# A change to a kernel

A Trainium2 kernel in raw Bass. Each change is traced through the code before it is run; then its result is given, and at the end why.

## The inputs

From the reference program:

~~~python
kernel_name = 'mk_xattn_ffn_d2_seqx_r8_44d623'
~~~

The reference program's inputs, by name, type and shape:

~~~text
x: float32 [32, 128, 128]
ctx_1024: float32 [32, 120, 128]
L0_xattn_fm_w: float32 [8, 8]
L0_xattn_fm_b: float32 [8]
L0_xattn_fc_w: float32 [128, 256]
L0_xattn_fc_b: float32 [128]
L0_ffn_w_red: float32 [128, 16]
L0_ffn_wg: float32 [8, 16]
L0_ffn_w1: float32 [8, 128, 512]
L0_ffn_b1: float32 [8, 512]
L0_ffn_w2: float32 [8, 512, 128]
L0_ffn_b2: float32 [8, 128]
L1_xattn_ln_g: float32 [128]
L1_xattn_ln_b: float32 [128]
L1_xattn_cln_g: float32 [128]
L1_xattn_cln_b: float32 [128]
L1_xattn_Wq: float32 [128, 1024]
L1_xattn_Wkv: float32 [128, 128]
L1_xattn_Wo: float32 [1024, 128]
L1_xattn_Wff1: float32 [128, 1024]
L1_xattn_Wff2: float32 [512, 128]
L1_ffn_router_w: float32 [8, 128]
L1_ffn_w1: float32 [8, 128, 512]
L1_ffn_w2: float32 [8, 512, 128]
~~~

## The kernel

This version passes the check below. Parts that the changes do not touch are left out, as marked.

~~~python
from contextlib import ExitStack
import concourse.bass as bass
# ... lines 3 to 8 stand in the diff
ACT = mybir.ActivationFunctionType
AX = mybir.AxisListType.X
B = 32
S = 128
D = 128
C = 120
H = 16
E = 8
F = 512
FC = F // 128
G = 4
# ... lines 20 to 25 stand in the diff
REGION = B * S + 128
DUMMY = E * REGION
PADS = E + E - 1
NT0 = B + E - 1
NT1 = 2 * B + E - 1
# ... lines 31 to 34 left out
K_EOFF = K_IOTA8 + E
K_PART = K_EOFF + E
K_TILE = K_PART + 1
# ... lines 38 to 44 stand in the diff
    eng.wait_ge(sem, n)
def steps(eng, begin, first, last, end, unroll, body):
# ... lines 47 to 53 left out
def alone(eng, tick, *waits):
    if all(isinstance(n, int) for _, n in waits):
        for sem, n in waits:
            reached(eng, sem, n)
        return
    for sem, n in waits:
        reached(eng, sem, n)
    eng.sem_inc(tick[eng.engine.name], 1)
def at_step(i, n):
    return isinstance(i, int) and i == n
def inside(i, shift, n=B):
    return not isinstance(i, int) or 0 <= i + shift < n
def build(nc, A):
    ctx = ExitStack()
    with ctx:
        def sb(name, shape, dt=F32):
            return ctx.enter_context(nc.sbuf_tensor(name, shape, dt))
        def sem(name):
            return ctx.enter_context(nc.semaphore(name))
        bank = [ctx.enter_context(nc.psum_tensor(f"bank{n}", [128, 512], F32)) for n in range(8)]
        xs = [nc.dram_tensor(f"sorted{n}", (DUMMY + (E - 1) * 128, PITCH), F32, kind="Internal").ap() for n in range(2)]
        ys = [nc.dram_tensor(f"expert_out{n}", ((1 + n) * B * S + PADS * 128, D), F32, kind="Internal").ap()
              for n in range(2)]
        cst = sb("cst", [128, K_N])
        x = sb("x_sb", [S, B, D])
        cx = sb("cx", [C, B, D])
# ... lines 80 to 82 left out
        vbias = sb("vbias", [128, 128])
        fcw = sb("fcw", [128, 2, D])
        fcb = sb("fcb", [128, D])
        wred = sb("wred", [16, D])
        wg = sb("wg", [E, 16])
        wgn = sb("wgn", [E, 16])
        wgT = sb("wgT", [16, E])
# ... lines 90 to 101 stand in the diff
        wo = sb("wo", [128, 8, D])
        wf1 = sb("wf1", [D, 2, F])
        wf2 = sb("wf2", [128, FC, D])
        lnp = sb("lnp", [D, 4])
        identb = sb("identb", [128, 128], BF16)
        trib = sb("trib", [128, 128], BF16)
        oneb = sb("oneb", [128, 128], BF16)
        sel0 = sb("sel0", [128, 4, G * C], BF16)
        sel1 = sb("sel1", [128, 8, C], BF16)
        ident = cst[:, K_ID:K_ID + 128]
        base = sb("base", [128, E])
# ... lines 113 to 122 stand in the diff
        mvc = sb("mvc", [128, 2, 2])
# ... lines 124 to 135 left out
        vz = sb("vz", [128, 128])
# ... lines 137 to 139 left out
        mx = sb("mx", [128, 128], BF16)
        mT = sb("mT", [128, 128], BF16)
        PT = sb("PT", [C, 4, 512])
        rec = sb("rec", [128, H])
        on = sb("on", [128, 1024])
# ... lines 145 to 153 left out
        hot = sb("hot", [128, 3, E], BF16)
        pos = sb("pos", [128, E])
        junk = sb("junk", [128, 8])
        junk2 = sb("junk2", [128, 8])
        slf = sb("slf", [128, 2])
        negm = sb("negm", [128, 1])
# ... lines 160 to 173 stand in the diff
        made_z = sem("made_z")
        with nc.Block() as block:
            @block.sync
            def _(sp):
# ... lines 178 to 205 stand in the diff
                v.tensor_copy(oneb[:], cst[:, K_ONE:K_ONE + 128]).then_inc(made, 1)
                for j in range(4):
                    v.tensor_scalar(sel0[:, j, :], cst[:, K_SEL0:K_SEL0 + G * C], cst[:, K_QUART + j:K_QUART + j + 1],
# ... lines 209 to 243 stand in the diff
            chain = sems["chain"]
            K = sems["K"]
# ... lines 246 to 290 left out
        (xr_stat, xr_rstd, xr_norm, tr_done, tr_out, lg_done, rk_done, chain, gexp) = (sem("a_" + n) for n in (
            "xr_stat", "xr_rstd", "xr_norm", "tr_done", "tr_out", "lg_done", "rk_done", "chain", "gexp"))
        scat = [sem(f"a_scat{p}") for p in range(2)]
# ... lines 294 to 300 stand in the diff
                def body(i, p):
# ... lines 302 to 340 left out
                    if inside(i, 2):
# ... lines 342 to 344 left out
                        pe.transpose(bank[4][:, 0:128], xn[:, p, :], ident)
                        pe.transpose(bank[4][:, 128:128 + C], cn[:, p, :], ident[0:C, 0:C]).then_inc(tf_done, 1)
# ... lines 347 to 352 stand in the diff
                        for c in range(2):
                            mm = pe.matmul(bank[1][:, 0:D], oT[:, 128 * c:128 * c + 128], fcw[:, c, :],
                                           start=(c == 0), stop=(c == 1))
# ... lines 356 to 365 stand in the diff
                        for j in range(4):
                            reached(pe, p_exp, 4 * i + j + 1)
# ... lines 368 to 449 left out
            def _(v):
                def body(i, p):
# ... lines 452 to 460 left out
                    if inside(i, -2):
# ... lines 462 to 464 left out
                        v.tensor_scalar(xr[:, p, 0, 0:D], x[:, bass.ds(i - 2, 1), :].rearrange("p b d -> p (b d)"),
                                        mv1[:, p, 0:1], rst[:, p, 1:2], ALU.subtract, ALU.mult).then_inc(xr_norm, 1)
                    if inside(i, 3):
                        if at_step(i, -3):
# ... lines 469 to 474 stand in the diff
                        alone(v, tick, (x_stat, 2 * (i + 3) + 1))
                        v.bn_aggr(mv[:, q, :], st6[:, 0, :]).then_inc(x_stat, 1)
                    if inside(i, -2):
# ... lines 478 to 513 stand in the diff
            def _(pool):
                def body(i, p):
# ... lines 516 to 520 left out
                    if inside(i, 3):
# ... lines 522 to 527 stand in the diff
                            "p b d -> p (b d)")).then_inc(c_copy, 1)
                        alone(pool, tick, (x_stat, 2 * (i + 3) + 2), (x_norm, i + 2))
# ... lines 530 to 535 stand in the diff
                                           fcb[:], ALU.add).then_inc(xpb_done, 1)
                    if inside(i, -1):
                        alone(pool, tick, (xr_stat, 2 * i))
                        pool.tensor_scalar(rstt[:, 1:2], mv1[:, q, 1:2], EPS, None, ALU.add).then_inc(xr_rstd, 1)
                        pool.wait_ge(xr_rstd, 2 * i - 1)
                        pool.tensor_tensor(rst[:, q, 1:2], rstt[:, 1:2], halves[:, 0:1], ALU.pow).then_inc(xr_rstd, 1)
                    if inside(i, -2):
                        alone(pool, tick, (xr_norm, i - 1))
                        pool.tensor_copy(xr[:, p, 0, D:ROW].bitcast(U32),
                                         cst[:, bass.ds(K_BACK + 2 * (i - 2), 1)]).then_inc(back0, 1)
# ... lines 546 to 548 left out
                steps(pool, -3, 5, 28, B + 1, 2, body)
# ... lines 550 to 557 stand in the diff
                    count = [0]
                    def step(ins):
                        count[0] += 1
# ... lines 561 to 592 stand in the diff
                    else:
                        v.wait_ge(ge, 1)
# ... lines 595 to 623 stand in the diff
            last = NT - 3
# ... lines 625 to 634 stand in the diff
                    def load(t, k):
                        r = sp.value_load(rtab[0:1, bass.ds(t, 1)], min_val=0, max_val=DUMMY + (E - 2) * 128)
                        reached(sp, t_done, t - 3)
                        reached(sp, back_out, t - 3)
                        sp.dma_start(xt[:, k, :], xs[layer][bass.ds(r, 128), 0:ROW]).then_inc(x_in[k], 16)
                    def body(t, k):
                        if at_step(t, -2):
                            load(0, 0)
                            load(1, 1)
                        if inside(t, 4, NT):
                            load(t + 4, k)
                    steps(sp, -2, 5, last - 4, NT, 4, body)
                @block.gpsimd
                def _(pool):
# ... lines 649 to 662 left out
                    for k in range(4):
                        pool.wait_ge(y_out[k], 16 * len(range(k, NT, 4)))
                @block.tensor
                def _(pe):
                    def body(t, k):
                        p = k % 2
# ... lines 669 to 701 stand in the diff
                    def body(t, k):
                        p = k % 2
# ... lines 704 to 749 stand in the diff
        y_in = [sem(f"b_y_in{p}") for p in range(2)]
        (x2_done, x_stat, c_stat, x_rstd, x_norm, c_norm, tf_done, tf_out, q_done, q_out, kv_done, kv_out,
         q_cast) = (sem("b_" + n) for n in (
# ... lines 753 to 760 left out
        (xr_stat, xr_rstd, xr_norm, xr_copy, tr_done, tr_out, lg_done, rk_done, chain) = (sem("b_" + n) for n in (
            "xr_stat", "xr_rstd", "xr_norm", "xr_copy", "tr_done", "tr_out", "lg_done", "rk_done", "chain"))
        K1 = 13
        ROUTE1 = dict(logits=bank[7][:, 0:E], ranks=bank[7][:, 128:128 + E],
                      totals=bank[7][:, 256:256 + E], chain=chain, K=K1)
        with nc.Block() as block:
            @block.sync
            def _(sp):
# ... lines 769 to 779 stand in the diff
                def body(i, p):
# ... lines 781 to 901 left out
            def _(act):
                def body(i, p):
# ... lines 904 to 931 left out
                    if inside(i, 2):
                        act.wait_ge(q_done, 2 * i + 5)
                        act.activation(qf[:, p, 0:512], bank[4][:, :], ACT.Copy).then_inc(q_out, 1)
                        act.wait_ge(kv_done, i + 3)
# ... lines 936 to 943 stand in the diff
            def _(v):
# ... lines 945 to 1031 left out
            def _(pool):
                def body(i, p):
                    q = 1 - p
                    if inside(i, -2):
                        alone(pool, tick, (xr_stat, 2 * (i - 1)))
# ... lines 1037 to 1042 stand in the diff
                        pool.tensor_copy(qb[:, 0, 0:512], qf[:, q, 0:512]).then_inc(q_cast, 1)
# ... lines 1044 to 1062 left out
                                                    xr[:, p, n, :], None).then_inc(scat2[p], 16)
# ... lines 1064 to 1072 stand in the diff
            def load(eng, n, y, row0):
                src = ys[1][row0 + n * CH * S:row0 + (n + 1) * CH * S, :]
                eng.dma_start(y[:, n * CH:(n + 1) * CH, :],
                              src.rearrange("(b s) d -> s b d", s=S)).then_inc(y_in[n], 16)
            @block.scalar
            def _(act):
                for n in range(B // CH):
                    load(act, n, y2, B * S)
            @block.vector
            def _(v):
                for n in range(B // CH):
                    v.wait_ge(y_in[n], 32)
                    for b in range(n * CH, (n + 1) * CH):
                        v.scalar_tensor_tensor(out=x[:, b, :], in0=y1[:, b, :], scalar=gate[:, 0, b:b + 1],
                                               in1=x[:, b, :], op0=ALU.mult, op1=ALU.add).then_inc(first, 1)
                    v.wait_ge(first, (n + 1) * CH)
                    for b in range(n * CH, (n + 1) * CH):
                        v.scalar_tensor_tensor(out=x[:, b, :], in0=y2[:, b, :], scalar=gate[:, 1, b:b + 1],
                                               in1=x[:, b, :], op0=ALU.mult, op1=ALU.add).then_inc(second, 1)
            @block.sync
            def _(sp):
                for n in range(B // CH):
                    load(sp, n, y1, 0)
                for n in range(B // CH):
                    sp.wait_ge(second, (n + 1) * CH)
                    sp.dma_start(A["out"][:, n * CH:(n + 1) * CH, :],
                                 x[:, n * CH:(n + 1) * CH, :]).then_inc(o_store, 16)
                sp.wait_ge(o_store, 16 * (B // CH))
def shape_constants(np):
# ... lines 1102 to 1115 left out
    k[:, K_TILE:K_TILE + NT1 + 1] = np.arange(NT1 + 1)
# ... lines 1117 to 1122 stand in the diff
           L1_xattn_cln_b, L1_xattn_Wq, L1_xattn_Wkv, L1_xattn_Wo, L1_xattn_Wff1, L1_xattn_Wff2,
# ... lines 1124 to 1131 left out
    for h in range(H):
        g, j = divmod(h, 4)
        for s in range(2):
# ... lines 1135 to 1150 stand in the diff
         for k, a in arrays.items()}
    A["out"] = nc.dram_tensor("out_x", (S, B, D), F32, kind="ExternalOutput").ap()
# ... lines 1153 to 1155 left out
~~~

## The check

Each version is built for the chip and then run in the instruction-level simulator with its race detector on. The run must end, and the outputs must be finite and agree with the reference within bounds. A version can fail by a data race, a semaphore race, a deadlock, NaN or inf, wrong values, a read of memory that it has not written, or a refusal by the build. The simulator fills memory that was never written with NaN and refuses most reads of bytes that still belong to an earlier tile.

## Change 1, to the kernel above

~~~diff
--- before.py
+++ after.py
@@ -3,6 +3,7 @@
 from concourse import mybir
 F32 = mybir.dt.float32
 BF16 = mybir.dt.bfloat16
+F16 = mybir.dt.float16
 U32 = mybir.dt.uint32
 I32 = mybir.dt.int32
 ALU = mybir.AluOpType
@@ -20,6 +21,7 @@
 HD0 = 8
 HD1 = 64
 EPS = 1e-5
+FIRST_X = 7
 OFF = -200.0
 ROW = D + 1
 PITCH = 144
@@ -38,7 +40,9 @@
 K_QUART = K_TILE + NT1 + 1
 K_BACK = K_QUART + 4
 K_PAD = K_BACK + 2 * B
-K_N = K_PAD + 2 * PADS
+K_HOT = K_PAD + 2 * PADS
+K_N = K_HOT + E
+WCH = 2 * E * F // B
 def reached(eng, sem, n):
     if isinstance(n, int) and n <= 0:
         return
@@ -90,12 +94,13 @@
         wsq = sb("wsq", [E, 4])
         halves = sb("halves", [128, 2])
         router = [sb(f"router{n}", [D, E]) for n in range(2)]
-        w1 = sb("w1", [D, E, F])
-        w2 = sb("w2", [128, E, FC, D])
-        shared = sb("shared", [128, E * F])
-        kz = shared[:, 0:2 * 4 * G * C].rearrange("p (s j c) -> p s j c", s=2, j=4)
-        b1 = shared[:].rearrange("p (e f) -> p e f", e=E)
-        b2 = sb("b2", [128, E, D])
+        w_hi = sb("w_hi", [128, 2 * E * F], F16)
+        w_lo = sb("w_lo", [128, 2 * E * F], F16)
+        w_new = sb("w_new", [128, 2, WCH])
+        bias = sb("bias", [64, F + D])
+        bias_hl = sb("bias_hl", [64, F + D], F16)
+        hotrow = sb("hotrow", [64, E, 128], F16)
+        kz = sb("kz", [128, 2, 4, G * C])
         wq = sb("wq", [D, 1024])
         wk2 = sb("wk2", [D, 2, HD1])
         wv1 = sb("wv1", [D, HD1])
@@ -113,10 +118,11 @@
         slotp = sb("slotp", [128, 2, 2], U32)
         gsum = sb("gsum", [128, B])
         gate = sb("gate", [128, 2, B])
-        padidx = sb("padidx", [128, E], U32)
+        padrow = sb("padrow", [1, E], I32)
         tcnt = sb("tcnt", [128, 4, E])
         tint = sb("tint", [128, E], I32)
         trow = sb("trow", [1, 3, NT1])
+        trow8 = sb("trow8", [1, NT1, E])
         etab = sb("etab", [1, NT1 + 8], I32)
         rtab = sb("rtab", [1, NT1 + 8], I32)
         mv = sb("mv", [128, 2, 2])
@@ -160,14 +166,17 @@
         yg = sb("yg", [128, 2, D])
         xt = sb("xt", [128, 4, ROW])
         back = sb("back", [128, 4], U32)
-        xtT = sb("xtT", [128, 2, 128])
-        hb = sb("hb", [128, 2, F])
+        xt_hi = sb("xt_hi", [128, 2, 128], F16)
+        xt_lo = sb("xt_lo", [128, 2, 128], F16)
         hg = sb("hg", [128, 2, F])
-        hT = sb("hT", [128, 2, F])
+        hg_hi = sb("hg_hi", [128, 2, F], F16)
+        hg_lo = sb("hg_lo", [128, 2, F], F16)
         yo = sb("yo", [128, 4, D])
-        ld_cst, ld_x0, ld_x, ld_w0, ld_moe0 = (sem(n) for n in ("ld_cst", "ld_x0", "ld_x", "ld_w0", "ld_moe0"))
-        ld_w1, ld_moe1 = sem("ld_w1"), sem("ld_moe1")
+        ld_cst, ld_x0, ld_x, ld_w0 = (sem(n) for n in ("ld_cst", "ld_x0", "ld_x", "ld_w0"))
+        ld_w1 = sem("ld_w1")
         made = sem("made")
+        made_b = sem("made_b")
+        ld_wg, ld_x1, ld_bias, bias_done = sem("ld_wg"), sem("ld_x1"), sem("ld_bias"), sem("bias_done")
         tick = {"DVE": sem("tick_vector"), "Pool": sem("tick_gpsimd")}
         made_p = sem("made_p")
         made_t = sem("made_t")
@@ -178,28 +187,29 @@
                 sp.dma_start(cst[:], A["cst"]).then_inc(ld_cst, 16)
                 sp.dma_start(x[:, 0:2, :], A["x"][:, 0:2, :]).then_inc(ld_x0, 16)
                 sp.dma_start(cx[:, 0:2, :], A["cx"][:, 0:2, :]).then_inc(ld_x0, 16)
-                sp.dma_start(x[:, 2:B, :], A["x"][:, 2:B, :]).then_inc(ld_x, 16)
-                sp.dma_start(cx[:, 2:B, :], A["cx"][:, 2:B, :]).then_inc(ld_x, 16)
-                sp.dma_start(w1[:], A["w1_0"]).then_inc(ld_moe0, 16)
-                sp.dma_start(w2[:], A["w2_0"]).then_inc(ld_moe0, 16)
-                sp.dma_start(b2[:], A["b2"].partition_broadcast(128)).then_inc(ld_moe0, 16)
             @block.scalar
             def _(act):
+                act.dma_start(wg[:], A["wg"]).then_inc(ld_wg, 16)
                 for dst, src in ((wz[:], A["wz"]), (zbias[:], A["zb"]), (vbias[:], A["vb"].partition_broadcast(128)),
-                                 (fcw[:], A["fcw"]), (fcb[:], A["fcb"].partition_broadcast(128)),
-                                 (wred[:], A["wred"]), (wg[:], A["wg"])):
+                                 (wred[:], A["wred"]), (fcw[:], A["fcw"]), (fcb[:], A["fcb"].partition_broadcast(128))):
                     act.dma_start(dst, src).then_inc(ld_w0, 16)
-                for dst, src in ((wq[:], A["wq"]), (wk2[:, 0, :], A["wk"]), (wk2[:, 1, :], A["wk"]), (wv1[:], A["wv"]),
-                                 (wo[:], A["wo"]), (wf1[:], A["wf1"]), (wf2[:], A["wf2"]), (lnp[:], A["lnp"]),
-                                 (router[1][:], A["router"])):
-                    act.dma_start(dst, src).then_inc(ld_w1, 16)
             @block.vector
             def _(v):
                 v.memset(mx[:], 0.0).then_inc(made, 1)
+                v.memset(bias[:], 0.0).then_inc(made_b, 1)
                 v.memset(halves[:, 0:1], -0.5).then_inc(made, 1)
                 v.memset(halves[:, 1:2], 0.5).then_inc(made, 1)
                 v.memset(v0[:, :, :, 16:17], 1.0).then_inc(made, 1)
                 v.memset(v1[:, :, HD1:HD1 + 1], 1.0).then_inc(made, 1)
+                v.wait_ge(ld_wg, 16)
+                v.tensor_tensor_reduce(wgn[:], wg[:], wg[:], 1.0, 0.0, ALU.mult, ALU.add,
+                                       wsq[:, 0:1]).then_inc(made, 1)
+                v.wait_ge(made_p, 1)
+                v.tensor_scalar(wsq[:, 2:3], wsq[:, 1:2], 1e-4, None, ALU.max).then_inc(made, 1)
+                v.wait_ge(made, 7)
+                v.reciprocal(wsq[:, 3:4], wsq[:, 2:3]).then_inc(made, 1)
+                v.wait_ge(made, 8)
+                v.tensor_scalar(wgn[:], wg[:], wsq[:, 3:4], None, ALU.mult).then_inc(made, 1)
                 v.wait_ge(ld_cst, 16)
                 v.tensor_copy(identb[:], ident).then_inc(made, 1)
                 v.tensor_copy(trib[:], cst[:, K_TRI:K_TRI + 128]).then_inc(made, 1)
@@ -209,35 +219,31 @@
                                     None, ALU.mult).then_inc(made, 1)
                 v.tensor_copy(sel1[:].rearrange("p a b -> p (a b)"), cst[:, K_SEL1:K_SEL1 + 8 * C]).then_inc(made, 1)
                 v.tensor_copy(base[:], cst[:, K_EOFF:K_EOFF + E]).then_inc(made, 1)
-                v.wait_ge(ld_w0, 112)
+                v.wait_ge(made_t, 1)
+                v.tensor_copy(wgT[:], bank[0][0:16, 0:E]).then_inc(made, 1)
+                v.wait_ge(ld_w0, 96)
+                v.tensor_copy(hotrow[:], cst[0:64, K_HOT:K_HOT + E].rearrange("p (e o) -> p e o", o=1).broadcast_to(
+                    [64, E, 128])).then_inc(made_b, 1)
                 v.tensor_tensor(wz[:].rearrange("p g c -> p (g c)"), wz[:].rearrange("p g c -> p (g c)"),
                                 cst[:, K_SIGN:K_SIGN + 512], ALU.mult).then_inc(made, 1)
                 v.tensor_tensor(zbias[:], zbias[:], cst[:, K_SCOL:K_SCOL + 1], ALU.mult).then_inc(made, 1)
-                v.wait_ge(made, 16)
+                v.wait_ge(made, 21)
                 v.tensor_copy(wv0[:].rearrange("p (g j e) -> p g j e", g=G, j=4),
                               wz[:].rearrange("p g (j e) -> p g j e", j=4)[:, :, :, 0:HD0]).then_inc(made, 1)
-                v.tensor_tensor_reduce(wgn[:], wg[:], wg[:], 1.0, 0.0, ALU.mult, ALU.add,
-                                       wsq[:, 0:1]).then_inc(made, 1)
-                v.wait_ge(made_p, 1)
-                v.tensor_scalar(wsq[:, 2:3], wsq[:, 1:2], 1e-4, None, ALU.max).then_inc(made, 1)
-                v.wait_ge(made, 19)
-                v.reciprocal(wsq[:, 3:4], wsq[:, 2:3]).then_inc(made, 1)
-                v.wait_ge(made, 20)
-                v.tensor_scalar(wgn[:], wg[:], wsq[:, 3:4], None, ALU.mult).then_inc(made, 1)
-                v.wait_ge(made_t, 1)
-                v.tensor_copy(wgT[:], bank[0][0:16, 0:E]).then_inc(made, 1)
                 v.wait_ge(made_t, 2)
                 v.tensor_copy(router[0][:], bank[1][:, 0:E]).then_inc(made, 1)
             @block.gpsimd
             def _(pool):
-                pool.memset(kz, 0.0).then_inc(made_z, 1)
-                pool.wait_ge(made, 18)
+                pool.wait_ge(made, 6)
                 pool.tensor_tensor(wsq[:, 1:2], wsq[:, 0:1], halves[0:E, 1:2], ALU.pow).then_inc(made_p, 1)
+                pool.memset(kz[:], 0.0).then_inc(made_z, 1)
             @block.tensor
             def _(pe):
-                pe.wait_ge(made, 21)
+                pe.wait_ge(made, 9)
+                pe.wait_ge(ld_cst, 16)
                 pe.transpose(bank[0][0:16, 0:E], wgn[:], ident[0:E, 0:E]).then_inc(made_t, 1)
-                pe.wait_ge(made, 22)
+                pe.wait_ge(ld_w0, 96)
+                pe.wait_ge(made, 19)
                 pe.matmul(bank[1][:, 0:E], wred[:], wgT[:], start=True, stop=True).then_inc(made_t, 1)
         def route(layer, v, p, b, sems, part):
             logits, ranks, totals = sems["logits"], sems["ranks"], sems["totals"]
@@ -294,7 +300,37 @@
         c_copy = sem("a_c_copy")
         back0, back1 = sem("a_back"), sem("b_back")
         ROUTE0 = dict(logits=bank[0][:, 0:E], ranks=bank[2][:, 0:E], totals=bank[2][:, 64:64 + E], chain=chain, K=10)
+        w_in = [[sem(f"w{layer}_in{p}") for p in range(2)] for layer in range(2)]
+        w_split = [sem(f"w{layer}_split") for layer in range(2)]
+        def load_weights(eng, layer):
+            def load(n, p):
+                reached(eng, w_split[layer], 3 * (n - 1))
+                eng.dma_start(w_new[:, p, :], A[f"w12_{layer}"][:, bass.ds(n * WCH, WCH)]).then_inc(w_in[layer][p], 16)
+            load(0, 0)
+            load(1, 1)
+            with eng.Fori(2, B - 1, 2) as n:
+                load(n, 0)
+                load(n + 1, 1)
+        def split_weights(pool, layer, n, p):
+            alone(pool, tick, (w_in[layer][p], 8 * (n - p) + 16))
+            part = bass.ds(n * WCH, WCH)
+            pool.tensor_copy(w_hi[:, part], w_new[:, p, :]).then_inc(w_split[layer], 1)
+            alone(pool, tick, (w_split[layer], 3 * n + 1))
+            pool.tensor_tensor(w_lo[:, part], w_new[:, p, :], w_hi[:, part], ALU.subtract).then_inc(w_split[layer], 2)
         with nc.Block() as block:
+            @block.sync
+            def _(sp):
+                for b0, b1_, ready in ((2, FIRST_X, ld_x1), (FIRST_X, B, ld_x)):
+                    sp.dma_start(x[:, b0:b1_, :], A["x"][:, b0:b1_, :]).then_inc(ready, 16)
+                    sp.dma_start(cx[:, b0:b1_, :], A["cx"][:, b0:b1_, :]).then_inc(ready, 16)
+                for row in (0, 32):
+                    sp.dma_start(bias[row:row + E, 0:F], A["b1"]).then_inc(ld_bias, 16)
+                    sp.dma_start(bias[row:row + E, F:F + D], A["b2"]).then_inc(ld_bias, 16)
+                for dst, src in ((wq[:], A["wq"]), (wk2[:, 0, :], A["wk"]), (wk2[:, 1, :], A["wk"]), (wv1[:], A["wv"]),
+                                 (wo[:], A["wo"]), (wf1[:], A["wf1"]), (wf2[:], A["wf2"]), (lnp[:], A["lnp"]),
+                                 (router[1][:], A["router"])):
+                    sp.dma_start(dst, src).then_inc(ld_w1, 16)
+                load_weights(sp, 0)
             @block.tensor
             def _(pe):
                 mtp = bank[3][:, 0:64].bitcast(BF16)
@@ -347,6 +383,12 @@
                     if inside(i, 0):
                         pv(1)
                         st(3)
+                    if inside(i, -2):
+                        pe.wait_ge(chain, 10 * (i - 2) + 6)
+                        if inside(i, 0):
+                            pe.wait_ge(p_exp, 4 * i + 3)
+                        pe.matmul(ROUTE0["ranks"], trib[:], hot[:, 0, :], start=True, stop=True)
+                        pe.matmul(ROUTE0["totals"], oneb[:], hot[:, 0, :], start=True, stop=True).then_inc(rk_done, 1)
                     if inside(i, -1):
                         pe.wait_ge(ot_out, i)
                         reached(pe, x1_done, i - 1)
@@ -356,10 +398,6 @@
                         mm.then_inc(fc_done, 1)
                     if inside(i, 0):
                         pv(2)
-                    if inside(i, -2):
-                        pe.wait_ge(chain, 10 * (i - 2) + 6)
-                        pe.matmul(ROUTE0["ranks"], trib[:], hot[:, 0, :], start=True, stop=True)
-                        pe.matmul(ROUTE0["totals"], oneb[:], hot[:, 0, :], start=True, stop=True).then_inc(rk_done, 1)
                     if inside(i, 1):
                         pe.wait_ge(q_cast, i + 2)
                         pe.wait_ge(k_exp, 5 * i + 6)
@@ -469,6 +507,8 @@
                             v.wait_ge(ld_x0, 32)
                             v.wait_ge(made, 23)
                         elif at_step(i, -1):
+                            v.wait_ge(ld_x1, 32)
+                        elif at_step(i, FIRST_X - 3):
                             v.wait_ge(ld_x, 32)
                         xi = x[:, bass.ds(i + 3, 1), :].rearrange("p b d -> p (b d)")
                         v.bn_stats(st6[:, 0, :], xi).then_inc(x_stat, 1)
@@ -478,36 +518,43 @@
                         v.wait_ge(lg_done, i - 1)
                         reached(v, gexp, i - 2)
                         route(0, v, p, i - 2, ROUTE0, 0)
+                    if inside(i, -2):
+                        v.wait_ge(rk_done, i - 1)
+                        route(0, v, p, i - 2, ROUTE0, 1)
                     if inside(i, -1):
                         v.wait_ge(fc_done, i)
                         v.wait_ge(xpb_done, i)
                         xo = x[:, bass.ds(i - 1, 1), :].rearrange("p b d -> p (b d)")
                         v.tensor_tensor(xo, bank[1][:, 0:D], xpb[:, q, :], ALU.add).then_inc(x1_done, 1)
+                    def maxima(j):
+                        v.wait_ge(sm_done, 4 * i + j + 5)
+                        v.tensor_reduce(mx[:, 32 * j:32 * j + G], bank[j][:, 0:G * C].rearrange("p (g k) -> p g k", g=G),
+                                        AX, ALU.max).then_inc(max_done, 1)
+                    if inside(i, 1):
+                        maxima(0)
+                    if inside(i, -1):
                         alone(v, tick, (x1_done, i))
                         v.bn_stats(st6[:, 1, :], xo).then_inc(xr_stat, 1)
+                    if inside(i, 1):
+                        maxima(1)
+                    if inside(i, -1):
                         alone(v, tick, (xr_stat, 2 * i - 1))
                         v.bn_aggr(mv1[:, q, :], st6[:, 1, :]).then_inc(xr_stat, 1)
+                    if inside(i, 1):
+                        maxima(2)
+                        maxima(3)
+                    if inside(i, 2):
+                        v.wait_ge(zv_done, i + 3)
+                        reached(v, v_exp, 2 * i + 4)
+                        v.tensor_tensor(vz[0:C, :], bank[4][0:C, 256:384], vbias[0:C, :], ALU.add).then_inc(vz_done, 1)
+                    if inside(i, 1):
+                        v.wait_ge(mt_done, i + 2)
+                        v.tensor_copy(mT[:], mtp_v).then_inc(mt_out, 1)
                     if inside(i, 3):
                         v.wait_ge(x_rstd, 2 * (i + 3) + 2)
                         reached(v, tf_done, i + 2)
                         v.tensor_scalar(xn[:, q, :], xi, mv[:, q, 0:1], rst[:, q, 0:1], ALU.subtract,
                                         ALU.mult).then_inc(x_norm, 1)
-                    if inside(i, -2):
-                        v.wait_ge(rk_done, i - 1)
-                        route(0, v, p, i - 2, ROUTE0, 1)
-                    if inside(i, 1):
-                        for j in range(4):
-                            v.wait_ge(sm_done, 4 * i + j + 5)
-                            v.tensor_reduce(mx[:, 32 * j:32 * j + G],
-                                            bank[j][:, 0:G * C].rearrange("p (g k) -> p g k", g=G), AX,
-                                            ALU.max).then_inc(max_done, 1)
-                    if inside(i, 2):
-                        v.wait_ge(zv_done, i + 3)
-                        reached(v, v_exp, 2 * i + 4)
-                        v.tensor_tensor(vz[0:C, :], bank[4][0:C, 256:384], vbias[0:C, :], ALU.add).then_inc(vz_done, 1)
-                    if inside(i, 1):
-                        v.wait_ge(mt_done, i + 2)
-                        v.tensor_copy(mT[:], mtp_v).then_inc(mt_out, 1)
                 mtp_v = bank[3][:, 0:64].bitcast(BF16)
                 steps(v, -3, 5, 28, B + 1, 2, body)
             @block.gpsimd
@@ -522,6 +569,8 @@
                         if at_step(i, -3):
                             pool.wait_ge(ld_x0, 32)
                         elif at_step(i, -1):
+                            pool.wait_ge(ld_x1, 32)
+                        elif at_step(i, FIRST_X - 3):
                             pool.wait_ge(ld_x, 32)
                         reached(pool, tf_done, i + 2)
                         pool.tensor_copy(cn[:, q, :], cx[:, bass.ds(i + 3, 1), :].rearrange(
@@ -530,6 +579,14 @@
                         pool.tensor_scalar(rstt[:, 0:1], mv[:, q, 1:2], EPS, None, ALU.add).then_inc(x_rstd, 1)
                         pool.wait_ge(x_rstd, 2 * (i + 3) + 1)
                         pool.tensor_tensor(rst[:, q, 0:1], rstt[:, 0:1], halves[:, 0:1], ALU.pow).then_inc(x_rstd, 1)
+                    if inside(i, 0):
+                        split_weights(pool, 0, i, p)
+                    if at_step(i, 4):
+                        pool.wait_ge(ld_bias, 64)
+                        pool.tensor_copy(bias_hl[:], bias[:]).then_inc(bias_done, 1)
+                        pool.wait_ge(bias_done, 1)
+                        pool.tensor_tensor(bias_hl[32:64, :], bias[32:64, :], bias_hl[32:64, :],
+                                           ALU.subtract).then_inc(bias_done, 1)
                     if inside(i, 0):
                         reached(pool, x1_done, i - 1)
                         pool.tensor_tensor(xpb[:, p, :], x[:, bass.ds(i, 1), :].rearrange("p b d -> p (b d)"),
@@ -550,8 +607,8 @@
         def table_and_pads(layer, NT, tag):
             tab, pads, pad_zero = sem(tag + "tab"), sem(tag + "pads"), sem(tag + "pad_zero")
             pad = qf[:].rearrange("p a b -> p (a b)")[:, 0:PADS * ROW].rearrange("p (k a) -> p k a", a=ROW)
-            gt = sem(tag + "gates")
-            ge = sem(tag + "gate_exp")
+            if layer == 1:
+                ge = sem(tag + "gate_exp")
             with nc.Block() as block:
                 @block.vector
                 def _(v):
@@ -561,32 +618,31 @@
                         ins.then_inc(tab, 1)
                         v.wait_ge(tab, count[0])
                     n, tl, cum, dd = (tcnt[:, k, :] for k in range(4))
-                    step(v.tensor_scalar(pos[:], base[:], cst[:, K_PART:K_PART + 1], None, ALU.add))
-                    step(v.tensor_copy(padidx[:], pos[:]))
+                    step(v.tensor_copy(padrow[:], base[0:1, :]))
                     v.wait_ge(pad_zero, 1)
                     step(v.tensor_copy(pad[:, :, D:ROW].bitcast(U32).rearrange("p k a -> p (k a)"),
                                        cst[:, K_PAD + layer * PADS:K_PAD + (layer + 1) * PADS]))
-                    v.memset(junk[:], 1.0).then_inc(gt, 1)
+                    step(v.memset(junk[:], 1.0))
                     step(v.tensor_tensor(n, base[:], cst[:, K_EOFF:K_EOFF + E], ALU.subtract))
                     step(v.tensor_scalar(n, n, 127.0, None, ALU.add))
                     step(v.tensor_copy(tint[:], n))
                     step(v.tensor_scalar(tint[:], tint[:], 7, None, ALU.arith_shift_right))
                     step(v.tensor_copy(tl, tint[:]))
-                    v.wait_ge(gt, 1)
                     step(v.tensor_tensor_scan(cum, junk[:], tl, 0.0, ALU.mult, ALU.add))
                     step(v.tensor_scalar(dd, tl, -128.0, float(REGION), ALU.mult, ALU.add))
                     t = cst[0:1, K_TILE:K_TILE + NT]
                     ex, row, s1 = (trow[:, k, 0:NT] for k in range(3))
-                    step(v.memset(ex, 0.0))
-                    step(v.tensor_scalar(row, t, 128.0, None, ALU.mult))
-                    for e in range(E):
-                        step(v.scalar_tensor_tensor(out=ex, in0=t, scalar=cum[0:1, e:e + 1], in1=ex,
-                                                    op0=ALU.is_ge, op1=ALU.add))
-                        step(v.tensor_scalar(s1, t, cum[0:1, e:e + 1], dd[0:1, e:e + 1], ALU.is_ge, ALU.mult))
-                        step(v.tensor_tensor(row, row, s1, ALU.add))
-                    step(v.tensor_scalar(s1, ex, float(E - 1), None, ALU.min))
-                    step(v.tensor_copy(etab[:, 0:NT], s1))
+                    behind = trow8[:, 0:NT, :]
+                    by_expert = lambda a: a[0:1, :].rearrange("p (o e) -> p o e", o=1).broadcast_to([1, NT, E])
+                    step(v.tensor_tensor(behind, t.rearrange("p (n o) -> p n o", o=1).broadcast_to([1, NT, E]),
+                                         by_expert(cum), ALU.is_ge))
+                    step(v.tensor_reduce(ex, behind, AX, ALU.add))
+                    step(v.tensor_tensor(behind, behind, by_expert(dd), ALU.mult))
+                    step(v.tensor_reduce(s1, behind, AX, ALU.add))
+                    step(v.scalar_tensor_tensor(out=row, in0=t, scalar=128.0, in1=s1, op0=ALU.mult, op1=ALU.add))
                     step(v.tensor_copy(rtab[:, 0:NT], row))
+                    step(v.tensor_scalar(ex, ex, float(E - 1), None, ALU.min))
+                    step(v.tensor_copy(etab[:, 0:NT], ex))
                     step(v.tensor_copy(base[:], cst[:, K_EOFF:K_EOFF + E]))
                     if layer == 0:
                         step(v.reciprocal(gate[:, 0, :], gsum[:]))
@@ -595,29 +651,29 @@
                         step(v.tensor_scalar(gsum[:], gate[:, 1, :], 1.0, None, ALU.add))
                         step(v.reciprocal(gate[:, 0, :], gsum[:]))
                         step(v.tensor_tensor(gate[:, 1, :], gate[:, 1, :], gate[:, 0, :], ALU.mult))
-                if layer == 0:
-                    @block.sync
-                    def _(sp):
-                        sp.dma_start(b1, A["b1"].partition_broadcast(128)).then_inc(ld_moe0, 16)
-                else:
+                @block.sync
+                def _(sp):
+                    for e in range(E):
+                        if e == 0:
+                            sp.wait_ge(tab, 1)
+                        r = sp.value_load(padrow[0:1, e:e + 1], min_val=0, max_val=DUMMY - 128)
+                        if e == 0:
+                            sp.wait_ge(tab, 2)
+                        sp.dma_start(xs[layer][bass.ds(r, 128), 0:ROW], pad[:, e, :]).then_inc(pads, 16)
+                    sp.dma_start(xs[layer][DUMMY:DUMMY + (E - 1) * 128, 0:ROW].rearrange("(k s) a -> s k a", s=128),
+                                 pad[:, E:PADS, :]).then_inc(pads, 16)
+                    sp.wait_ge(pads, 16 * (E + 1))
+                if layer == 1:
                     @block.scalar
                     def _(act):
                         act.activation(gate[:, 1, :], gsum[:], ACT.Exp).then_inc(ge, 1)
                 @block.gpsimd
                 def _(pool):
                     pool.memset(pad, 0.0).then_inc(pad_zero, 1)
-                    pool.wait_ge(tab, 3)
-                    pool.dma_start(xs[layer][DUMMY:DUMMY + (E - 1) * 128, 0:ROW].rearrange("(k s) a -> s k a", s=128),
-                                   pad[:, E:PADS, :]).then_inc(pads, 16)
-                    for e in range(E):
-                        pool.indirect_dma_start(xs[layer], bass.IndirectOffsetOnAxis(ap=padidx[:, e:e + 1], axis=0),
-                                                pad[:, e, :], None).then_inc(pads, 16)
-                    pool.wait_ge(pads, 16 * (E + 1))
-                    if layer == 0:
-                        for q in range(2):
+                    for q in range(2):
+                        if layer == 0:
                             pool.wait_ge(scat[q], 8 * B)
-                    else:
-                        for q in range(2):
+                        else:
                             pool.wait_ge(scat2[q], 16 * B)
         table_and_pads(0, NT0, "t0_")
         def experts(layer, NT, tag):
@@ -625,10 +681,8 @@
             x_in = [sem(f"{tag}x_in{k}") for k in range(4)]
             y_out = [sem(f"{tag}y_out{k}") for k in range(4)]
             back_out = sem(tag + "back_out")
-            (t_done, t_out, h_done, hb_done, g_done, ht_done, ht_out, y_done, y_sb) = (
-                sem(tag + n) for n in ("t_done", "t_out", "h_done", "hb_done", "g_done", "ht_done", "ht_out",
-                                       "y_done", "y_sb"))
-            ld = (ld_moe0, 64) if layer == 0 else (ld_moe1, 32)
+            (t_done, hi_out, lo_out, h_done, g_done, lo_done, y_done, y_sb) = (
+                sem(tag + n) for n in ("t_done", "hi_out", "lo_out", "h_done", "g_done", "lo_done", "y_done", "y_sb"))
             with nc.Block() as block:
                 @block.sync
                 def _(sp):
@@ -669,33 +723,38 @@
                         if inside(t, 2, NT):
                             k2 = (k + 2) % 4
                             pe.wait_ge(x_in[k2], 4 * (t + 2 - k2) + 16)
-                            reached(pe, t_out, t + 1)
+                            reached(pe, lo_out, t + 1)
                             pe.transpose(bank[6 + p][:, 0:128], xt[:, k2, 0:D], ident).then_inc(t_done, 1)
                         if inside(t, 1, NT):
-                            if at_step(t, -1):
-                                pe.wait_ge(*ld)
                             e = pe.value_load(etab[0:1, bass.ds(t + 1, 1)], min_val=0, max_val=E - 1)
-                            reached(pe, (hb_done if layer == 0 else g_done), t)
-                            pe.wait_ge(t_out, t + 2)
-                            pe.matmul(bank[1 - p][:, :], xtT[:, 1 - p, :],
-                                      w1[:].rearrange("p e f -> p (e f)")[:, bass.ds(e * F, F)],
-                                      start=True, stop=True).then_inc(h_done, 1)
+                            reached(pe, g_done, 2 * t)
+                            pe.wait_ge(lo_out, t + 2)
+                            for c in range(FC):
+                                o = bank[1 - p][:, 128 * c:128 * c + 128]
+                                if layer == 0:
+                                    pe.matmul(o, bias_hl[:, 128 * c:128 * c + 128],
+                                              hotrow[:].rearrange("p e n -> p (e n)")[:, bass.ds(e * 128, 128)],
+                                              start=True, stop=False)
+                                at = bass.ds(e * F + c * 128, 128)
+                                pe.matmul(o, w_hi[:, at], xt_hi[:, 1 - p, :], start=(layer == 1), stop=False)
+                                pe.matmul(o, w_hi[:, at], xt_lo[:, 1 - p, :], start=False, stop=False)
+                                mm = pe.matmul(o, w_lo[:, at], xt_hi[:, 1 - p, :], start=False, stop=True)
+                            mm.then_inc(h_done, 1)
                         if inside(t, -1, NT):
                             e = pe.value_load(etab[0:1, bass.ds(t - 1, 1)], min_val=0, max_val=E - 1)
-                            pe.wait_ge(ht_out, t)
+                            pe.wait_ge(lo_done, t)
                             reached(pe, y_sb, t - 2)
+                            o = bank[5 - p][:, 0:D]
+                            if layer == 0:
+                                pe.matmul(o, hotrow[:].rearrange("p e n -> p (e n)")[:, bass.ds(e * 128, 128)],
+                                          bias_hl[:, F:F + D], start=True, stop=False)
                             for c in range(FC):
-                                mm = pe.matmul(bank[5 - p][:, 0:D], hT[:, 1 - p, 128 * c:128 * c + 128],
-                                               w2[:].rearrange("p e c d -> p (e c d)")[:, bass.ds(e * F + c * D, D)],
-                                               start=(c == 0), stop=(c == FC - 1))
+                                at = bass.ds(e * F + (E * F + c * 128), 128)
+                                hi, lo = (h[:, 1 - p, 128 * c:128 * c + 128] for h in (hg_hi, hg_lo))
+                                pe.matmul(o, hi, w_hi[:, at], start=(layer == 1 and c == 0), stop=False)
+                                pe.matmul(o, hi, w_lo[:, at], start=False, stop=False)
+                                mm = pe.matmul(o, lo, w_hi[:, at], start=False, stop=(c == FC - 1))
                             mm.then_inc(y_done, 1)
-                        if inside(t, 0, NT):
-                            pe.wait_ge(g_done, t + 1)
-                            reached(pe, ht_out, t - 1)
-                            for c in range(FC):
-                                mm = pe.transpose(bank[2 + p][:, 128 * c:128 * c + 128],
-                                                  hg[:, p, 128 * c:128 * c + 128], ident)
-                            mm.then_inc(ht_done, 1)
                     steps(pe, -2, 5, last, NT, 4, body)
                 @block.scalar
                 def _(act):
@@ -704,46 +763,33 @@
                         if inside(t, 2, NT):
                             act.wait_ge(t_done, t + 3)
                             reached(act, h_done, t + 1)
-                            act.activation(xtT[:, p, :], bank[6 + p][:, 0:128], ACT.Copy).then_inc(t_out, 1)
+                            act.activation(xt_hi[:, p, :], bank[6 + p][:, 0:128], ACT.Copy).then_inc(hi_out, 1)
                         if inside(t, 1, NT):
-                            reached(act, ht_done, t)
-                            if layer == 0:
-                                act.wait_ge(hb_done, t + 2)
-                                act.activation(hg[:, 1 - p, :], hb[:, 1 - p, :], ACT.Gelu).then_inc(g_done, 1)
-                            else:
-                                act.wait_ge(h_done, t + 2)
-                                act.activation(hg[:, 1 - p, :], bank[1 - p][:, :], ACT.Gelu).then_inc(g_done, 1)
+                            act.wait_ge(h_done, t + 2)
+                            reached(act, lo_done, t)
+                            act.activation(hg[:, 1 - p, :], bank[1 - p][:, :], ACT.Gelu).then_inc(g_done, 1)
+                            reached(act, y_done, t)
+                            act.activation(hg_hi[:, 1 - p, :], bank[1 - p][:, :], ACT.Gelu).then_inc(g_done, 1)
                     steps(act, -2, 5, last, NT, 4, body)
                 @block.vector
                 def _(v):
                     def body(t, k):
                         p = k % 2
-                        if inside(t, 1, NT) and layer == 0:
-                            if at_step(t, -1):
-                                v.wait_ge(ld_moe0, 64)
-                            e = v.value_load(etab[0:1, bass.ds(t + 1, 1)], min_val=0, max_val=E - 1)
-                            reached(v, g_done, t)
-                            v.wait_ge(h_done, t + 2)
-                            v.tensor_tensor(hb[:, 1 - p, :], bank[1 - p][:, :],
-                                            shared[:, bass.ds(e * F, F)],
-                                            ALU.add).then_inc(hb_done, 1)
+                        if inside(t, 2, NT):
+                            v.wait_ge(hi_out, t + 3)
+                            v.tensor_tensor(xt_lo[:, p, :], bank[6 + p][:, 0:128], xt_hi[:, p, :],
+                                            ALU.subtract).then_inc(lo_out, 1)
                         if inside(t, -1, NT):
-                            if layer == 0:
-                                e = v.value_load(etab[0:1, bass.ds(t - 1, 1)], min_val=0, max_val=E - 1)
                             v.wait_ge(y_done, t)
                             k1 = (k - 1) % 4
                             if inside(t, -5, NT):
                                 v.wait_ge(y_out[k1], 4 * (t - 1 - k1))
-                            if layer == 0:
-                                v.tensor_tensor(yo[:, k1, :], bank[5 - p][:, 0:D],
-                                                b2[:].rearrange("p e d -> p (e d)")[:, bass.ds(e * D, D)],
-                                                ALU.add).then_inc(y_sb, 1)
-                            else:
-                                v.tensor_copy(yo[:, k1, :], bank[5 - p][:, 0:D]).then_inc(y_sb, 1)
-                        if inside(t, 0, NT):
-                            v.wait_ge(ht_done, t + 1)
-                            reached(v, y_done, t - 1)
-                            v.tensor_copy(hT[:, p, :], bank[2 + p][:, :]).then_inc(ht_out, 1)
+                            v.tensor_copy(yo[:, k1, :], bank[5 - p][:, 0:D]).then_inc(y_sb, 1)
+                        if inside(t, 1, NT):
+                            v.wait_ge(g_done, 2 * t + 4)
+                            reached(v, y_done, t)
+                            v.tensor_tensor(hg_lo[:, 1 - p, :], hg[:, 1 - p, :], hg_hi[:, 1 - p, :],
+                                            ALU.subtract).then_inc(lo_done, 1)
                     steps(v, -2, 5, last, NT, 4, body)
         experts(0, NT0, "e0_")
         scat2 = [sem(f"b_scat{p}") for p in range(2)]
@@ -769,11 +815,16 @@
                 def load(b, p):
                     reached(sp, x2_done, b - 1)
                     sp.dma_start(yg[:, p, :], ys[0][bass.ds(b * S, S), :]).then_inc(y_in[p], 16)
-                load(0, 0)
-                load(1, 1)
+                def load_w(b, p):
+                    reached(sp, w_split[1], 3 * (b - 1))
+                    sp.dma_start(w_new[:, p, :], A["w12_1"][:, bass.ds(b * WCH, WCH)]).then_inc(w_in[1][p], 16)
+                for b in range(2):
+                    load(b, b)
+                    load_w(b, b)
                 with sp.Fori(2, B - 1, 2) as b:
-                    load(b, 0)
-                    load(b + 1, 1)
+                    for p in range(2):
+                        load(b + p if p else b, p)
+                        load_w(b + p if p else b, p)
             @block.tensor
             def _(pe):
                 mtp = bank[3][:, 0:64].bitcast(BF16)
@@ -936,8 +987,6 @@
                         act.activation(kf[:, p, 0:C], bank[7][:, 0:C], ACT.Copy).then_inc(kv_out, 1)
                         act.activation(kb[:, 0, 0:C], bank[7][:, 0:C], ACT.Copy).then_inc(kv_out, 1)
                         act.activation(v1[:, p, 0:HD1], bank[7][0:C, 128:128 + HD1], ACT.Copy).then_inc(kv_out, 1)
-                act.dma_start(w1[:], A["w1_1"]).then_inc(ld_moe1, 16)
-                act.dma_start(w2[:], A["w2_1"]).then_inc(ld_moe1, 16)
                 act.wait_ge(ld_w1, 144)
                 steps(act, -3, 5, 28, B + 1, 2, body)
             @block.vector
@@ -1037,6 +1086,8 @@
                         pool.tensor_scalar(rstt[:, 1:2], mv1[:, p, 1:2], EPS, None, ALU.add).then_inc(xr_rstd, 1)
                         pool.wait_ge(xr_rstd, 2 * (i - 2) + 1)
                         pool.tensor_tensor(rst[:, p, 1:2], rstt[:, 1:2], halves[:, 0:1], ALU.pow).then_inc(xr_rstd, 1)
+                    if inside(i, 0):
+                        split_weights(pool, 1, i, p)
                     if inside(i, 1):
                         reached(pool, sm_done, 4 * (i + 1))
                         alone(pool, tick, (q_out, i + 2))
@@ -1064,9 +1115,8 @@
                 steps(pool, -3, 5, 28, B + 1, 2, body)
         table_and_pads(1, NT1, "t1_")
         experts(1, NT1, "e1_")
-        CH = 4
-        y1 = w1[:].rearrange("p e f -> p (e f)").rearrange("p (b d) -> p b d", d=D)
-        y2 = w2[:].rearrange("p e c d -> p (e c) d")
+        CH = 8
+        y1, y2 = (w[:].bitcast(F32).rearrange("p (b d) -> p b d", d=D) for w in (w_hi, w_lo))
         y_in = [sem(f"c_y_in{n}") for n in range(B // CH)]
         first, second, o_store = sem("c_first"), sem("c_second"), sem("o_store")
         with nc.Block() as block:
@@ -1117,6 +1167,7 @@
     k[:, K_QUART:K_QUART + 4] = r[:, None] // 32 == np.arange(4)
     k[:, K_BACK:K_BACK + 2 * B] = r[:, None] + (S * np.arange(B)[:, None] + [0, B * S]).reshape(-1)
     k[:, K_PAD:K_PAD + 2 * PADS] = r[:, None] + (np.array([[1], [2]]) * B * S + 128 * np.arange(PADS)).reshape(-1)
+    k[:64, K_HOT:K_HOT + E] = r[:64, None] % 32 == np.arange(E)
     return k
 def kernel(x, ctx_1024, L0_xattn_fm_w, L0_xattn_fm_b, L0_xattn_fc_w, L0_xattn_fc_b, L0_ffn_w_red, L0_ffn_wg,
            L0_ffn_w1, L0_ffn_b1, L0_ffn_w2, L0_ffn_b2, L1_xattn_ln_g, L1_xattn_ln_b, L1_xattn_cln_g,
@@ -1135,16 +1186,18 @@
             wz[HD0 * h:HD0 * h + HD0, g, 32 * j + 8 * s:32 * j + 8 * s + 8] = fm_w.T
             zb[32 * j + 8 * s:32 * j + 8 * s + 8, 0] = fm_b
     wkv = n(L1_xattn_Wkv)
-    w2_layout = lambda w: n(w).reshape(E, FC, 128, D).transpose(2, 0, 1, 3)
+    def experts_layout(w1, w2):
+        first = n(w1).transpose(1, 0, 2).reshape(D, E * F)
+        return np.concatenate([first, n(w2).reshape(E, FC, 128, D).transpose(2, 0, 1, 3).reshape(128, E * F)], 1)
     arrays = dict(
         cst=shape_constants(np), x=n(x).transpose(1, 0, 2), cx=n(ctx_1024).transpose(1, 0, 2), wz=wz, zb=zb,
         vb=np.concatenate([fm_b] * H), fcw=n(L0_xattn_fc_w).T.reshape(2, 128, D).transpose(1, 0, 2),
-        fcb=n(L0_xattn_fc_b), wred=n(L0_ffn_w_red).T, wg=n(L0_ffn_wg), w1_0=n(L0_ffn_w1).transpose(1, 0, 2),
-        w2_0=w2_layout(L0_ffn_w2), b1=n(L0_ffn_b1), b2=n(L0_ffn_b2), wq=n(L1_xattn_Wq), wk=wkv[:, :HD1],
+        fcb=n(L0_xattn_fc_b), wred=n(L0_ffn_w_red).T, wg=n(L0_ffn_wg), w12_0=experts_layout(L0_ffn_w1, L0_ffn_w2),
+        b1=n(L0_ffn_b1), b2=n(L0_ffn_b2), wq=n(L1_xattn_Wq), wk=wkv[:, :HD1],
         wv=wkv[:, HD1:], wo=n(L1_xattn_Wo).reshape(8, 128, D).transpose(1, 0, 2),
         wf1=n(L1_xattn_Wff1).reshape(D, 2, F), wf2=n(L1_xattn_Wff2).reshape(FC, 128, D).transpose(1, 0, 2),
         lnp=np.stack([n(L1_xattn_ln_g), n(L1_xattn_ln_b), n(L1_xattn_cln_g), n(L1_xattn_cln_b)], 1),
-        router=n(L1_ffn_router_w).T, w1_1=n(L1_ffn_w1).transpose(1, 0, 2), w2_1=w2_layout(L1_ffn_w2))
+        router=n(L1_ffn_router_w).T, w12_1=experts_layout(L1_ffn_w1, L1_ffn_w2))
     arrays = {"in_" + k: np.ascontiguousarray(a) for k, a in arrays.items()}
     nc = bacc.Bacc("TRN2", target_bir_lowering=False, num_devices=1)
     A = {k[3:]: nc.dram_tensor(k, a.shape, mybir.dt.from_np(a.dtype), kind="ExternalInput").ap()
~~~

### Trace

1. The diff, in order.
   - Constants: `F16`, `FIRST_X = 7`, `K_HOT`, `WCH` = 2·8·512/32 = 256.
   - Buffers: `w1/w2/shared/b2` become `w_hi/w_lo/w_new`, `bias`, `bias_hl`, `hotrow` and a separate `kz`; `padrow` and `trow8` are new; `xtT/hb/hT` become hi/lo pairs.
   - Setup block: `made` renumbered, weight loads moved.
   - Layer 0: SP block, `load_weights`, `split_weights`; ranks matmul moved; DVE order changed.
   - `table_and_pads`: pads moved to SP, table vectorised.
   - `experts`: transposed hidden layer, fp16 hi/lo products.
   - Layer 1: weight loads interleaved on SP, splits on Pool.
   - Final block: `CH = 8`, `y1/y2` alias `w_hi/w_lo`. Host layout.

2. Space. Removed: 3·16384 + 4096 + 1024 + 4096 + 4096 + 32 = 62496 bytes. Added: 32768 + 2048 + 2560 + 1280 + 2048 + 15360 + 5120 + 32 + 2272 = 63488, plus 32 in `cst`. Growth is about 1 KiB; the total cannot be formed.

3. Are the renumbered `made` waits right? Memsets 1–5, `tensor_tensor_reduce` 6, max 7, reciprocal 8, `wgn` 9, identb/trib/oneb 10–12, sel0 16, sel1 17, base 18, wgT 19, wz 20, zbias 21, wv0 22, router 23. Pool waits 6, PE waits 9 and 19, DVE waits 21 before `wv0`; layer 0 still waits 23. Six DMAs raise `ld_w0` to 96 and `wg` has its own 16. PE's transpose also waits `ld_cst`. Each count matches its producer.

4. Bias. `bias` is zeroed in the setup block, four DMAs fill rows 0–7 and 32–39 in the next, and Pool waits `ld_bias, 64` at step 4. `bias_hl[32:64]` becomes the fp16 residual; unused rows stay 0. `hotrow` rows e and e+32 are one, so the K=64 product gives hi+lo of expert e. The first expert read follows in a later block.

5. Input loads. `ld_x1` covers rows 2–6; at i=-1 row 2 is first read. At i=4 row 7 is first read, and step 4 is outside the loop (which starts at 5), so the `FIRST_X - 3` branch is taken on both DVE and Pool.

6. Weight split. The load of chunk n waits `3 * (n - 1)`: chunk 2 needs 3, which is chunk 0 fully split. The split of chunk 0 waits 16 on its parity semaphore, chunk 2 waits 32, chunk 30 waits 256. Only one load per slot is in flight, so no other increment can fill the count. The subtraction waits `3n+1`. The +2 on `tensor_tensor` is unusual, since the Trainium skill's overview says compute semaphores step by 1. Is that a refusal? The arithmetic 1+2=3 is consistent, and no shown check refuses it. It remains a small risk.

7. Moved ranks matmul. It writes bank 2, where score tile 2 sits. `pe.wait_ge(p_exp, 4 * i + 3)` means exp of j=2 has finished reading bank 2 (j=0 gives 4i+1). At i=32,33 there are no scores. The `chain` producer, DVE route part 0, comes before `x1` on DVE, so it does not need the later `fc_done`. DVE route part 1 now precedes `fc_done`, matching PE's new order. No cycle.

8. DVE reordering. `x_norm` for row i+3 moves past `mT`; the PE transpose in step i uses row i+2, normalised one step earlier. Pool's `(x_norm, i + 2)` is likewise met earlier. `bn_aggr` for row i-1 falls after `maxima(1)`; its consumer, Pool's `xr_rstd`, comes late in the step. Whether PE's score matmuls wait on any of this lies in omitted lines.

9. Pads. SP waits `tab, 1` before `value_load` and `tab, 2` before the DMA; these are the `padrow` and `pad` writes. The largest start is 7·REGION+4096 = DUMMY−128, in bounds. Pad rows follow the used rows, so they are disjoint from in-flight scatters. Nine DMAs match `16 * (E + 1)`. The table computes `sum(t >= cum)` and `128t + sum((t >= cum)*dd)`, the old formulas; `ex` is reduced before `behind` is overwritten, and each `step` waits.

10. Experts, step t, parity p. Row t+2: the transpose waits `lo_out` t+1, so row t is out of bank 6+p. ACT's `xt_hi` waits `h_done` t+1, and DVE's `xt_lo` waits `hi_out` t+3. Is ACT reading the bank while DVE reads it? No: `hi_out` comes at completion. Row t+1: PE waits `g_done` 2t, both Gelus of row t-1. ACT then writes `hg` after `lo_done` t and `hg_hi` after `y_done` t; DVE waits `g_done` 2t+4. Row t-1: PE waits `lo_done` t, written in DVE step t-2, and `y_sb` t-2. At t=-1, `h` of row 0 needs `lo_out` 1, from step -2. Every wait points to an earlier step or an earlier instruction; no cycle.

11. Operands and values. `o = w.T @ xt` gives [f, token]; `hg_hi` chunks are then stationary [f, token] against w2 at `E*F + e*F + c*128`, matching `experts_layout`. Each column group's `start` clears bits bank-wide, but earlier groups are already complete; the Trainium skill's PSUM page says bits, not data, are cleared. In layer 0 the bias matmul starts each group; in layer 1 the first product does. The dropped lo·lo term is near 2^-22 relative.

12. Layer 1 SP queue. `load(i+3)` now stands behind `load_w(i+2)`, which needs split i on Pool, which follows `(xr_stat, 2 * (i - 1))`, row i-2. Does DVE produce that before it needs `yg` of row i+3? The DVE lines are left out, so a cycle cannot be shown or excluded. Start-up: load 2 needs one `x2_done`, and split 0 needs only w chunk 0, loaded up front.

13. Tail. 8192 fp16 values bitcast to 4096 fp32 = 32·128; four chunks of 8, each semaphore getting 16 from SP and 16 from ACT, meet `wait_ge 32`. `ld_w1` gets nine DMAs = 144.

14. Weighing. No fault is established in the printed lines. The riskiest new access is the rank write into bank 2, closed by `pe.wait_ge(p_exp, 4 * i + 3)`; the residual risk is step 12's queue coupling, a possible deadlock. The forecast is a pass.

Verdict before the run: it passes the check (chance of passing: 71 in 100).

### Result

The version failed with a data race.

~~~text
RaceCondition: Serialization hazard (Pool instruction with Q7 core 2 reading SBUF partitions 32-47 then Pool instruction with Q7 core 0 reading SBUF partitions 32-47): the earlier instruction completes at semaphore $153 >= 16 and engine Pool has only waited for $153 >= 0 when the current instruction issues; two Q7 cores both reading, or both writing, the same 16 SBUF partitions at the same time can corrupt data and hang the Pool engine (seen on trn2 hardware). Make the Pool engine wait for the earlier instruction's completion before it issues the current one.
Earlier instruction:
I-2597 :  PL DMACopy out=[dt.float32@sorted0_set:[[144, 34688], [1, 144]]] in=[dt.float32@xr_set+258:[[516, 128], [1, 129]], dt.uint32@slotp_set+2:[[4, 128], [1, 1]], R[Pool_last_index_2595]] queue=qPoolDynamic mode=Copy oob_is_err=True cce_op=AluOpType.bypass single_packet=False ant_dge_precooked=False  update:S[a_scat1]+=16
Current instruction:
I-2616 :  PL TensorTensor wait:S[bias_done]>=1 out=[dt.float16@bias_hl_set+20480:[[640, 32], [1, 640]]] in=[dt.float32@bias_set+20480:[[640, 32], [1, 640]], dt.float16@bias_hl_set+20480:[[640, 32], [1, 640]]] op=AluOpType.subtract  update:S[bias_done]++1
~~~

## Trying a fix

The message pairs two Pool instructions: the earlier scatter from `xr`, which has Q7 core 2 on partitions 32-47 and completes at `a_scat1` ($153) >= 16, and the current subtraction into `bias_hl[32:64, :]`. Its operands start at partition 32 and the cores are counted from there, so core 0 reads 32-47. The two can overlap, because at step 4 Pool waits only for `ld_bias` and `bias_done`, never for the scatter. The change's residual on rows 32-63 set this off. Waiting for the scatter would cure only one side: the next full-height Pool instruction, the `xpb` add, follows the subtraction with no wait for `bias_done` 2. The repair chosen here is to keep a compute operand starting at 32 off Pool. DVE has no Q7 cores, so both bias instructions move there together. No other printed Pool operand starts above partition 0.

~~~diff
--- before.py
+++ after.py
@@ -522,4 +522,10 @@
                         v.wait_ge(rk_done, i - 1)
                         route(0, v, p, i - 2, ROUTE0, 1)
+                    if at_step(i, 4):
+                        v.wait_ge(ld_bias, 64)
+                        v.tensor_copy(bias_hl[:], bias[:]).then_inc(bias_done, 1)
+                        v.wait_ge(bias_done, 1)
+                        v.tensor_tensor(bias_hl[32:64, :], bias[32:64, :], bias_hl[32:64, :],
+                                        ALU.subtract).then_inc(bias_done, 1)
                     if inside(i, -1):
                         v.wait_ge(fc_done, i)
@@ -582,10 +588,4 @@
                     if inside(i, 0):
                         split_weights(pool, 0, i, p)
-                    if at_step(i, 4):
-                        pool.wait_ge(ld_bias, 64)
-                        pool.tensor_copy(bias_hl[:], bias[:]).then_inc(bias_done, 1)
-                        pool.wait_ge(bias_done, 1)
-                        pool.tensor_tensor(bias_hl[32:64, :], bias[32:64, :], bias_hl[32:64, :],
-                                           ALU.subtract).then_inc(bias_done, 1)
                     if inside(i, 0):
                         reached(pool, x1_done, i - 1)
~~~

Pool no longer runs a compute instruction that starts at partition 32, so neither the scatter before it nor the add after it can meet the other core numbering. DVE waits for the four bias loads, which wait on nothing in this block, and for its own copy; both subtraction inputs start in one quadrant. Space is unchanged and values stay the same. The main risk is a later fault that this one hid, such as the layer 1 queue coupling of step 12. Chance of passing: 77 in 100.

The patched version passed the check.

The run confirms that moving both bias instructions to DVE clears the race; the patched version was not run on a chip. The patch cures the fault and keeps the residual, at the price of two more instructions in DVE's queue. The cause's "waits only for `ld_bias` and `bias_done`" holds for that block alone: in step 4 Pool also executes `pool.wait_ge(ld_x, 32)` and the wait in `split_weights`.

## Why change 1 failed

The deciding rule comes from the message and holds on trn2: a Pool compute instruction counts its Q7 cores from its operand's start partition, and two cores must not both read, or both write, the same 16 partitions at once. A wait for the copy's `bias_done` does not order the scatter.

Before the change both biases were broadcast over 128 partitions and added on DVE. The printed Pool operands all began at partition 0, so each group of 16 partitions had the same core in each of them.

A chip is exposed too: the message says such reads "can corrupt data and hang the Pool engine (seen on trn2 hardware)". Whether this pair would collide in a given execution was not tested.

The trace in hindsight. Step 4 went wrong. It quoted `bias_hl[32:64]` and checked only the values, the `ld_bias` wait and the later read; it did not ask whether the start partition matters on Pool and never looked at the scatters still in flight. Step 14 therefore found no fault and named another access, the rank write, as the riskiest.

The printed code had the evidence: a Pool operand beginning at 32 among Pool instructions beginning at 0, with no wait on `scat` beside it. The layer-0 scatter itself stands in left-out lines, but layer 1's, `xr[:, p, n, :], None).then_inc(scat2[p], 16)`, is printed in the Pool body, and `pool.wait_ge(scat[q], 8 * B)` shows that the last layer-0 scatters are waited for in a later block. The Trainium skill's GPSIMD page warns that Pool instructions in sequence are no barrier between cores, though its warning is about reading what another core wrote; the shifted numbering comes from the message.

Step 3's count holds, since the `bias` memset raises `made_b` and not `made`. Step 6's refusal over the +2 did not occur: the patched version keeps that line. Step 12's queue coupling stands in the patched version too, and it passed.

To carry over. When a change adds a Pool compute instruction whose operands start at a partition other than 0, compare its core-to-partition map with the Pool instructions and Pool-issued DMAs around it, before and after. Where two different cores would both read, or both write, the same 16 partitions, look for a wait on the earlier one's completion semaphore.
